# A change to a kernel

A Trainium2 kernel in raw Bass. Each change is traced through the code before it is run; then its result is given, and at the end why.

## The inputs

From the reference program:

~~~python
kernel_name = 'mk_lm_tower_d1_tok_ids2048_r4_417db0'
~~~

The reference program's inputs, by name, type and shape:

~~~text
x: int32 [32, 128]
L0_tok_weight: float32 [32000, 512]
L0_tok_lora_A: float32 [16, 32000]
L0_tok_lora_B: float32 [512, 16]
L0_tok_magnitude: float32 [512]
L0_attn_w_q: float32 [512, 512]
L0_attn_w_k: float32 [512, 512]
L0_attn_w_v: float32 [512, 512]
L0_attn_w_o: float32 [512, 512]
L0_ffn_Wr: float32 [8, 512]
L0_ffn_Wg: float32 [8, 352, 512]
L0_ffn_Wu: float32 [8, 352, 512]
L0_ffn_Wd: float32 [8, 512, 352]
L0_ffn_Wsg: float32 [704, 512]
L0_ffn_Wsu: float32 [704, 512]
L0_ffn_Wsd: float32 [512, 704]
~~~

## The kernel

This version passes the check below. Parts that the changes do not touch are left out, as marked.

~~~python
from contextlib import ExitStack
import concourse.bass as bass
from concourse import mybir
F32 = mybir.dt.float32
F32R = mybir.dt.float32r
BF16 = mybir.dt.bfloat16
I32 = mybir.dt.int32
U32 = mybir.dt.uint32
ALU = mybir.AluOpType
ACT = mybir.ActivationFunctionType
X_AXIS = mybir.AxisListType.X
P = 128
SEQS, T = 32, 128
D = 512
KT = D // P
HEADS, DH = 16, 32
GROUPS = P // DH
PER_GROUP = HEADS // GROUPS
VOCAB, RANK = 32000, 16
LORA_SCALE = 2.0
EXPERTS, TOP = 8, 2
LN_EPS = 1e-5
QUANT_MIN = 1e-5
QMAX = 127.0
ROUNDER = 1.5 * 2.0**23
CHUNK = 1000
CHUNKS = VOCAB // CHUNK
HALF = CHUNK // 2
SEQ_GROUP = 4
assert CHUNKS == SEQS
def after(eng, semaphore, value):
    if not isinstance(value, int) or value > 0:
        eng.wait_ge(semaphore, value)
def row(tile, i):
    return tile[:, bass.ds(i, 1), :].rearrange("p a d -> p (a d)")
def embed(nc, ids, table, table_t, lora_a, lora_a_t, lora_b_t, magnitude_t, attn_ws, H, wT, w_scale, S_bc, ident, ones):
    with ExitStack() as ctx:
        def sb(name, shape, dt=F32):
            return ctx.enter_context(nc.sbuf_tensor(name, shape, dt))
        def ps(name, shape):
            return ctx.enter_context(nc.psum_tensor(name, shape, F32))
        def sem(name):
            return ctx.enter_context(nc.semaphore(name))
# ... lines 44 to 107 left out
        def _(pool):
# ... lines 109 to 134 left out
            ahead = SEQ_GROUP + 2
# ... lines 136 to 145 left out
        def _(act):
# ... lines 147 to 150 left out
            for n in range(4):
                act.activation(wT[n][:, :, :], w_f[n], ACT.Abs, accum_out=w_sum[:, n:n + 1]).then_inc(w_abs, 1)
            act.wait_ge(b_in, 16 * 8)
            act.activation(b_split[:, :], b_f[:, :], ACT.Copy, scale=LORA_SCALE).then_inc(b_hi, 1)
            def high_part(c, g, q):
                act.wait_ge(a_in[q], (g + 1) * 32)
                after(act, normed, 2 * KT + (c - 3) * KT)
                act.activation(a_split[q][0:64, :], a_f[:, q, :], ACT.Copy).then_inc(a_hi, 1)
# ... lines 159 to 164 left out
            def copy_group(g):
                act.wait_ge(group_turned, g + 1)
                act.activation(a_group_t[:, :], turn_ps[:, 0:P], ACT.Copy).then_inc(group_copied, 1)
            def ternary(n):
                act.activation(w_f[n], w_f[n], ACT.Copy, bias=ROUNDER, scale=w_inv[:, n:n + 1]).then_inc(w_step, 1)
                act.wait_ge(w_step, n * 2 + 1)
                act.activation(wT[n][:, :, :], w_f[n], ACT.Sign, bias=minus_rounder[:, :]).then_inc(w_step, 1)
# ... lines 172 to 191 left out
        def _(dve):
# ... lines 193 to 200 left out
            dve.tensor_scalar(wrap[:, :], ids_f[:, :], 0.0, float(VOCAB), ALU.is_lt, ALU.mult).then_inc(ids_step, 1)
            dve.wait_ge(ids_step, 2)
            dve.tensor_tensor(ids_f[:, :], ids_f[:, :], wrap[:, :], ALU.add).then_inc(ids_step, 1)
# ... lines 204 to 208 left out
            dve.scalar_tensor_tensor(out=b_split[32:64, :], in0=b_f[32:64, :], scalar=LORA_SCALE, in1=b_split[32:64, :].bitcast(F32),
                                     op0=ALU.mult, op1=ALU.subtract).then_inc(b_lo, 1)
            def add_products(c, g, q, k):
# ... lines 212 to 215 left out
                dve.tensor_tensor(w, w, norm_ps[k % 2][:, :, 0:HALF], ALU.add).then_inc(added, 1)
            def add_part(c, q):
                dve.wait_ge(squared, 4 * KT + (c + 1) * KT)
                dve.wait_ge(part_added, c + 2)
                dve.tensor_tensor(total[:, :], total[:, :], part[:, q % 2, :], ALU.add).then_inc(part_added, 1)
            def group_rows(g):
# ... lines 222 to 224 left out
                dve.tensor_scalar(a_group[:, :].rearrange("p (s r) -> p s r", s=SEQ_GROUP), a_rows[:, bass.ds(g * SEQ_GROUP, SEQ_GROUP), :],
                                  LORA_SCALE, None, ALU.mult).then_inc(grouped, 1)
            def add_lora(i, j):
                dve.wait_ge(lora_done, i + 1)
                dve.tensor_tensor(row(H, i), row(H, i), lora_ps[j % 2][:, :], ALU.add).then_inc(lora_free, 1)
            def trip(g, first):
                for q in range(4):
                    c = g * 4 + q
                    for k in range(KT):
                        add_products(c, g, q, k)
                        if k == 1:
# ... lines 236 to 238 left out
                            elif not first:
# ... lines 240 to 246 left out
            dve.tensor_scalar(w_scale[:, :], misc_ps[:, 0:4], 1.0 / (D * D), QUANT_MIN, ALU.mult, ALU.max).then_inc(w_scaled, 1)
            dve.wait_ge(w_scaled, 1)
            dve.reciprocal(w_inv[:, :], w_scale[:, :]).then_inc(w_scaled, 1)
# ... lines 250 to 256 left out
            dve.tensor_tensor(col_scale[:, :], root[:, :], mag[:, :], ALU.mult).then_inc(scaled, 1)
            dve.wait_ge(scaled, 1)
            for k in range(KT):
                dve.tensor_scalar(diag[:, k, :], ident[:, :], col_scale[:, k:k + 1], None, ALU.mult).then_inc(diagonal, 1)
            add_lora(SEQS - 1, 3)
            dve.wait_ge(spread, 1)
            dve.tensor_copy(S_bc[:, :], misc_ps[:, :]).then_inc(norm_out, 1)
            dve.wait_ge(norm_out, 1)
        @block.tensor
        def _(pe):
# ... lines 267 to 270 left out
            def products(c, q, lora):
                pe.wait_ge(a_lo, 4 + c + 1)
                for k in range(KT):
                    pe.wait_ge(added, c * KT + k + 1)
                    for h in range(2):
                        mm = pe.matmul(norm_ps[k % 2][:, h, 0:HALF], b_split[:, k * P:(k + 1) * P],
                                       a_split[q][:, h * HALF:(h + 1) * HALF], start=True, stop=True)
                    mm.then_inc(normed, 1)
                    if k % 2 and lora:
                        lora_half(*lora, k // 2)
            def turn_group(g):
                pe.wait_ge(grouped, g + 1)
                pe.transpose(turn_ps[:, 0:P], a_group[:, :], ident[:, :]).then_inc(group_turned, 1)
            def lora_half(i, j, g, half):
# ... lines 285 to 287 left out
                at = slice(half * D // 2, (half + 1) * D // 2)
                mm = pe.matmul(lora_ps[j % 2][:, at], a_group_t[DH * j:DH * (j + 1), :], b_rep[DH * j:DH * (j + 1), at], start=True, stop=True)
                if half:
                    mm.then_inc(lora_done, 1)
# ... lines 292 to 303 left out
            for j in range(2, 4):
                for half in range(2):
                    lora_half(SEQS - 4 + j, j, trips - 1, half)
            for k in range(KT):
                pe.wait_ge(diagonal, k + 1)
                mm = pe.matmul(misc_ps[:, k * P:(k + 1) * P], ones[:, :], diag[:, k, :], start=(k == 0), stop=(k == KT - 1),
                               skip_group_check=True)
            mm.then_inc(spread, 1)
class Live:
    def __init__(self, step, odd, back):
        self.i = step - back
        self.b = (odd + back) % 2
        self.yes = not isinstance(self.i, int) or 0 <= self.i < SEQS
        self.next = self.i + 1
def attend(nc, packed, w_stage, router_t, x2_dram, x2T_dram, H, wT, w_scale, S_bc, ident, ones, gate_values, gate_experts):
    with ExitStack() as ctx:
        def sb(name, shape, dt=F32):
            return ctx.enter_context(nc.sbuf_tensor(name, shape, dt))
        def pair(name, shape, dt=F32):
            return [sb(f"{name}{i}", shape, dt) for i in range(2)]
        def ps(name, shape, dt=F32):
            return ctx.enter_context(nc.psum_tensor(name, shape, dt))
# ... lines 326 to 332 stand in the diff
        carried = sb("carried", [P, 6])
        carried_b = sb("carried_b", [P, 1])
        stats = sb("stats", [P, 6])
        moments = pair("moments", [P, 2])
        rstd = pair("rstd", [P, 2])
        y = pair("y", [P, D])
        absmax = sb("absmax", [P, 1])
        dequant = pair("dequant", [P, 1])
# ... lines 341 to 347 stand in the diff
        QT = pair("QT", [P, KT, T])
        K_T = pair("K_T", [P, KT, T])
        VX = pair("VX", [P, HEADS, DH + 1])
        neg_max = sb("neg_max", [P, HEADS])
        prob = sb("prob", [P, GROUPS, PER_GROUP * T])
        probT = sb("probT", [P, GROUPS, PER_GROUP * T])
        inv_sum = sb("inv_sum", [P, GROUPS, PER_GROUP])
        attn = sb("attn", [P, D])
        absmax2 = sb("absmax2", [P, 1])
        dequant2 = sb("dequant2", [P, 1])
# ... lines 358 to 364 stand in the diff
        rstd2 = sb("rstd2", [P, 2])
        x2 = pair("x2", [P, D])
        x2T = pair("x2T", [P, KT, T])
        neg_logit = sb("neg_logit", [P, 1])
        e_logit = sb("e_logit", [P, EXPERTS])
        e_sum = sb("e_sum", [P, 1])
        e_inv = sb("e_inv", [P, 1])
        gate = sb("gate", [P, EXPERTS])
        top_v = sb("top_v", [P, 8])
        top_i = sb("top_i", [P, 8], U32)
        S = ps("S", [P, GROUPS, 512])
# ... lines 376 to 403 stand in the diff
                for u in range(2):
                    run(pair_of_steps * 2 + (LOOP_FROM + u), (LOOP_FROM + u) % 2)
            for k in range(LOOP_TO, LAST + 1):
                run(k, k % 2)
        @block.sync
# ... lines 409 to 415 stand in the diff
                    sp.wait_ge(x2T_done, route.next)
                    sp.dma_start(x2T_dram[bass.ds(route.i, 1), :, :].rearrange("s p d -> (s p) d"),
                                 x2T[route.b][:, :, :].rearrange("p k t -> p (k t)")).then_inc(x2T_out[route.b], 16)
            steps(sp, body)
            sp.wait_ge(stage_in, 16)
            for b in range(2):
                sp.wait_ge(x2_out[b], 16 * SEQS // 2)
                sp.wait_ge(x2T_out[b], 16 * SEQS // 2)
        @block.gpsimd
        def _(pool):
            pool.memset(eps[:, :], LN_EPS).then_inc(const_made, 1)
# ... lines 427 to 438 stand in the diff
                    pool.tensor_tensor(diag[fit.b][:, :], ident[:, :], dequant[fit.b][:, 0:1].to_broadcast([P, P]), ALU.mult).then_inc(diag_done, 1)
                    pool.wait_ge(diag_done, fit.next)
                if norm.yes:
                    pool.wait_ge(moments_done, norm.next)
                    after(pool, y_done, norm.i)
                    pool.tensor_tensor(rstd[norm.b][:, 0:1], moments[norm.b][:, 1:2], eps[:, :], ALU.add).then_inc(eps_added, 1)
                    pool.wait_ge(eps_added, norm.next)
                    pool.tensor_tensor(rstd[norm.b][:, 1:2], rstd[norm.b][:, 0:1], minus_half[:, :], ALU.pow).then_inc(rstd_done, 1)
                    pool.wait_ge(rstd_done, norm.next)
                if out.yes:
                    pool.wait_ge(moments2_done, out.next)
                    pool.tensor_tensor(rstd2[:, 0:1], moments2[:, 1:2], eps[:, :], ALU.add).then_inc(eps2_added, 1)
                    pool.wait_ge(eps2_added, out.next)
# ... lines 452 to 461 stand in the diff
                    for m in range(PER_GROUP):
                        h = j * PER_GROUP + m
                        e = act.activation(prob[:, j, m * T:(m + 1) * T], S[:, j, m * T:(m + 1) * T], ACT.Exp, bias=neg_max[:, h:h + 1])
                    e.then_inc(exp_done, 1)
                def copy_probs(j):
# ... lines 467 to 514 stand in the diff
            steps(act, body)
        @block.vector
        def _(dve):
            dve.tensor_scalar(qk_scale[:, :], w_scale[:, 0:1], w_scale[:, 1:2], DH**-0.5, ALU.mult, ALU.mult).then_inc(dve_const, 1)
            dve.memset(carried_b[:, :], 0.0).then_inc(dve_const, 1)
            dve.wait_ge(dve_const, 2)
            carriers = (residual_done, stats2_done, rows_scaled, stats_done, gate_done, top_v_done)
            def carry(semaphore, value):
# ... lines 523 to 593 stand in the diff
                    dve.wait_ge(rstd_done, norm.next)
                    after(dve, z_done, norm.i - 1)
                    dve.tensor_scalar(y[norm.b][:, :], row(H, norm.i), moments[norm.b][:, 0:1], rstd[norm.b][:, 1:2], ALU.subtract, ALU.mult).then_inc(y_done, 1)
                if out.yes:
                    carry(stats2_done, out.next)
                    dve.bn_aggr(moments2[:, :], stats2[:, :]).then_inc(moments2_done, 1)
                if norm.yes:
                    dve.wait_ge(y_done, norm.next)
                    dve.tensor_reduce(absmax[:, :], y[norm.b][:, :], X_AXIS, ALU.max, apply_absolute_value=True).then_inc(absmax_done, 1)
                    dve.wait_ge(absmax_done, norm.next)
                    after(dve, diag_done, norm.i - 1)
# ... lines 605 to 614 stand in the diff
                    dve.wait_ge(e_inv_done, route.next)
                    dve.tensor_scalar(gate[:, :], e_logit[:, :], e_inv[:, 0:1], None, ALU.mult).then_inc(gate_done, 1)
                    carry(gate_done, route.next)
                    dve.max(top_v[:, :], gate[:, :]).then_inc(top_v_done, 1)
                    carry(top_v_done, route.next)
                    dve.max_index(top_i[:, :], top_v[:, :], gate[:, :]).then_inc(top_i_done, 1)
# ... lines 621 to 638 stand in the diff
                        mm = pe.transpose(bank[PROBS_BANK[j]][:, m * T:(m + 1) * T], prob[:, j, m * T:(m + 1) * T], ident[:, :])
                    mm.then_inc(prob_turned, 1)
                def heads(j):
                    pe.wait_ge(probT_done, score.i * GROUPS + j + 1)
                    for m in range(PER_GROUP):
# ... lines 644 to 667 stand in the diff
                    after(pe, attn_done, score.i)
                    for m in range(KT):
                        for j in range(GROUPS):
                            at = slice(DH * j, DH * (j + 1))
# ... lines 672 to 686 stand in the diff
                        pe.wait_ge(V_done, proj.next)
                    after(pe, e_done, route.i)
                    for k in range(KT):
# ... lines 690 to 700 stand in the diff
                        pe.wait_ge(K_scaled, proj.next)
# ... lines 702 to 712 stand in the diff
                        pe.wait_ge(K_scaled, proj.next)
# ... lines 714 to 723 stand in the diff
                    if route.yes:
                        pe.wait_ge(e_done, route.next)
# ... lines 726 to 731 stand in the diff
UP_COLS = KT * 2 * ROUTED_F
DOWN_COLS = len(F_TILES) * D
PACKED = UP_COLS + DOWN_COLS
PIECES = ((0, UP_COLS // 2), (UP_COLS // 2, UP_COLS), (UP_COLS, PACKED))
BLOCK = 2 * P
TOKENS = SEQS * T
SHARED_BLOCKS = TOKENS // BLOCK
ROUTED_BLOCKS = TOP * TOKENS // BLOCK + EXPERTS - 1
SLOT_TILES = ROUTED_BLOCKS * BLOCK // P
def experts(nc, packed, w_stage, x2_dram, x2T_dram, slot_token, y_dram, out, H, ident, ones, gate_values, gate_experts):
    with ExitStack() as ctx:
        def sb(name, shape, dt=F32):
            return ctx.enter_context(nc.sbuf_tensor(name, shape, dt))
        def ps(name, shape, dt=F32):
            return ctx.enter_context(nc.psum_tensor(name, shape, dt))
        def sem(name):
            return ctx.enter_context(nc.semaphore(name))
        w_hi = [sb(f"w_hi{i}", [P, PACKED], F32R) for i in range(2)]
        w_lo = [sb(f"w_lo{i}", [P, PACKED], F32R) for i in range(2)]
        xr = [sb(f"xr{i}", [P, 2, D]) for i in range(2)]
        xT_hi = [sb(f"xT_hi{i}", [P, KT, BLOCK], F32R) for i in range(2)]
# ... lines 753 to 757 left out
        y = sb("y_rows", [P, 2, D])
        comb = [sb(f"comb{i}", [P, TOP, D]) for i in range(2)]
# ... lines 760 to 768 left out
        E, SE = EXPERTS, EXPERTS * SEQS
# ... lines 770 to 772 left out
        before = early(comb[1], 0, E, SEQS)
# ... lines 774 to 814 left out
        def turned(odd, kind):
            return split(xT_ps) if kind == "B" else xr[odd][:, :, :].rearrange("p r (k t) -> p k r t", k=KT)
        def w_buffer(odd, kind):
            return (odd + 1) % 2 if kind == "B" else 0
        def each_block(eng, body, after_first=None, after_second=None):
            body(0, 0, "A", None, "A")
            if after_first:
                after_first()
            body(1, 1, "A", "A", "A")
            if after_second:
                after_second()
            with eng.Fori(0, (B_FROM - 4) // 2) as m:
                for u in range(2):
                    body(m * 2 + (2 + u), u, "A", "A", "A")
# ... lines 829 to 844 left out
        def _(sp):
# ... lines 846 to 849 left out
            def load_rows(n, odd, first):
                after(sp, xT_lo_done, n - 1)
                sp.dma_start(xr[odd][:, :, :], x2T_dram[bass.ds((n - first) * 2, 2), :, :].rearrange("s p d -> p s d")).then_inc(rows_in[odd], 16)
# ... lines 853 to 882 left out
            def store_out(i):
                sp.wait_ge(combined, (i + 1) * TOP)
                sp.dma_start(out[bass.ds(i, 1), :, :].rearrange("s p d -> (s p) d"), row(H, i)).then_inc(out_stored, 16)
# ... lines 886 to 890 left out
        def _(pool):
            pool.iota(expert_no, pattern=[[1, E], [0, SEQS]], base=0, channel_multiplier=0, allow_small_or_imprecise_dtypes=True).then_inc(made, 1)
            pool.iota(block_no, pattern=[[1, ROUTED_BLOCKS], [0, E]], base=0, channel_multiplier=0, allow_small_or_imprecise_dtypes=True).then_inc(made, 1)
            pool.iota(token_i[:, :], pattern=[[T, SEQS]], base=0, channel_multiplier=1).then_inc(made, 1)
# ... lines 895 to 925 left out
        def _(act):
# ... lines 927 to 944 left out
            def body(n, odd, kind, kind_before, kind_after):
                if kind_after:
                    turned_hi(n + 1, 1 - odd, kind_after)
                new = kind_after == "B" or (kind, kind_after) == ("B", "C")
                w = w_of(n + 1, kind_after) if new else None
                buffer = w_buffer(1 - odd, kind_after) if new else None
                if new:
                    act.wait_ge(up_done, n * 3)
                    weights_hi(w, 0, buffer)
                    weights_hi(w, 1, buffer)
                for j, (_, f) in enumerate(F_TILES):
                    act.wait_ge(up_done, n * 3 + j + 1)
                    after(act, h_done, (n - 1) * 3 + j + 1)
                    act.activation(act_g[0:f, j, :], up_ps[j][0:f, 0:BLOCK], ACT.Silu).then_inc(silu_done, 1)
                    act.wait_ge(h_done, n * 3 + j + 1)
                    after(act, down_done, (n - 1) * 2)
                    act.activation(h_hi[odd][0:f, j, :], h[0:f, j, :], ACT.Copy).then_inc(h_hi_done, 1)
                take_y(n - 1, kind_before)
                if new:
                    act.wait_ge(down_done, n * 2)
                    weights_hi(w, 2, buffer)
# ... lines 966 to 971 left out
        def _(dve):
# ... lines 973 to 1042 left out
            def body(n, odd, kind, kind_before, kind_after):
                if kind_after:
                    turned_lo(n + 1, 1 - odd, kind_after)
                new = kind_after == "B" or (kind, kind_after) == ("B", "C")
                w = w_of(n + 1, kind_after) if new else None
                buffer = w_buffer(1 - odd, kind_after) if new else None
                if new:
                    weights_lo(w, 0, buffer)
                    weights_lo(w, 1, buffer)
                for j, (_, f) in enumerate(F_TILES):
                    dve.wait_ge(silu_done, n * 3 + j + 1)
                    after(dve, h_lo_done, (n - 1) * 3 + j + 1)
                    dve.tensor_tensor(h[0:f, j, :], act_g[0:f, j, :], up_ps[j][0:f, BLOCK:2 * BLOCK], ALU.mult).then_inc(h_done, 1)
                    dve.wait_ge(h_hi_done, n * 3 + j + 1)
                    dve.tensor_tensor(h_lo[odd][0:f, j, :], h[0:f, j, :], h_hi[odd][0:f, j, :].bitcast(F32), ALU.subtract).then_inc(h_lo_done, 1)
                take_y(n - 1, kind_before)
                if new:
                    weights_lo(w, 2, buffer)
                if kind == "C" and kind_before == "C":
                    dve.wait_ge(y_taken, n * 2)
                    if not isinstance(n, int) or n > C_FROM + 1:
                        for r in range(2):
                            combine((n - (C_FROM + 1)) * 2 + r, r)
# ... lines 1066 to 1076 left out
        def _(pe):
# ... lines 1078 to 1087 left out
            def up(n, odd, w, buffer):
# ... lines 1089 to 1091 left out
                for j, (start, f) in enumerate(F_TILES):
                    after(pe, h_done, (n - 1) * 3 + j + 1)
                    for half in range(2):
                        for k in range(KT):
                            c = k * 2 * ROUTED_F + half * ROUTED_F + start
                            mm = three(up_ps[j][0:f, half * BLOCK:(half + 1) * BLOCK], w_hi[buffer][:, c:c + f], w_lo[buffer][:, c:c + f],
                                       xT_hi[odd][:, k, :], xT_lo[odd][:, k, :], k == 0, k == KT - 1)
                    mm.then_inc(up_done, 1)
            def down(n, odd, w, buffer):
                pe.wait_ge(h_lo_done, n * 3 + 3)
                pe.wait_ge(w_lo_done[2], w + 1)
                for r in range(2):
                    after(pe, y_taken, n * 2)
                    for j, (_, f) in enumerate(F_TILES):
                        c = UP_COLS + j * D
                        mm = three(down_ps[r][:, :], h_hi[odd][0:f, j, r * P:(r + 1) * P], h_lo[odd][0:f, j, r * P:(r + 1) * P],
                                   w_hi[buffer][0:f, c:c + D], w_lo[buffer][0:f, c:c + D], j == 0, j == 2)
                    mm.then_inc(down_done, 1)
            def body(n, odd, kind, kind_before, kind_after):
                if kind_after == "B":
                    turn(n + 1, 1 - odd)
                up(n, odd, w_of(n, kind), w_buffer(odd, kind))
                if kind_before:
                    down(n - 1, 1 - odd, w_of(n - 1, kind_before), w_buffer(1 - odd, kind_before))
            def turn(n, odd):
                pe.wait_ge(rows_gathered[odd], (n - B_FROM - odd) * 16 + 32)
                after(pe, xT_lo_done, n)
                for r in range(2):
                    for k in range(KT):
                        mm = pe.transpose(xT_ps[:, k, r * P:(r + 1) * P], xr[odd][:, r, k * P:(k + 1) * P], ident[:, :])
                mm.then_inc(x_turned, 1)
            each_block(pe, body, count_choices)
            down(N - 1, 0, LAST_W, 0)
def tower(nc, a, out):
    x2_dram = nc.dram_tensor("x2_rows", [TOKENS, D], F32, kind="Internal").ap()
    x2T_dram = nc.dram_tensor("x2_turned", [SEQS, P, D], F32, kind="Internal").ap()
    y_dram = nc.dram_tensor("slot_rows", [SLOT_TILES * P, D], F32, kind="Internal").ap()
    slot_token = nc.dram_tensor("slot_token", [SLOT_TILES * P, 1], I32, kind="Internal").ap()
    with ExitStack() as ctx:
        def sb(name, shape, dt=F32):
            return ctx.enter_context(nc.sbuf_tensor(name, shape, dt))
        H = sb("H", [P, SEQS, D])
        ident, ones = sb("ident", [P, P]), sb("ones", [P, P])
        gate_values, gate_experts = sb("gate_values", [P, SEQS, TOP]), sb("gate_experts", [P, SEQS, TOP])
        w_stage = sb("w_stage", [P, PACKED])
        with ExitStack() as attention:
            wT = [attention.enter_context(nc.sbuf_tensor(f"wT_{n}", [P, KT, D], BF16)) for n in "qkvo"]
            w_scale = attention.enter_context(nc.sbuf_tensor("w_scale", [P, 4], F32))
            S_bc = attention.enter_context(nc.sbuf_tensor("S_bc", [P, D], F32))
# ... lines 1141 to 1182 left out
~~~

## The check

Each version is built for the chip and then run in the instruction-level simulator with its race detector on. The run must end, and the outputs must be finite and agree with the reference within bounds. A version can fail by a data race, a semaphore race, a deadlock, NaN or inf, wrong values, a read of memory that it has not written, or a refusal by the build. The simulator fills memory that was never written with NaN and refuses most reads of bytes that still belong to an earlier tile. The race detector takes semaphore waits and drains, with what follows from them, as order. Queue order serves between TensorE's matmuls and transposes, except in the row-tile case below; on another engine it does not order a compute instruction's write after an earlier compute instruction's read, whatever the distance. It also counts as data races, when nothing orders them, two engines on one PSUM bank and 32-partition quadrant, reads included; two matmuls from different row tiles of one tiling mode into one bank and quadrant; and two Pool instructions in which different Q7 cores both read or both write the same 16 partitions, the cores being counted from each operand's start partition. A wait on an engine's compute instruction covers its earlier compute instructions. Most reads of SBUF or PSUM bytes last written under another tensor's name are refused, padding included.

## Change 1, to the kernel above

~~~diff
--- before.py
+++ after.py
@@ -326,7 +326,6 @@
         def sem(name):
             return ctx.enter_context(nc.semaphore(name))
         wr = sb("wr", [P, KT, EXPERTS])
-        ident_b = sb("ident_b", [P, P], BF16)
         eps = sb("eps", [P, 1])
         minus_half = sb("minus_half", [P, 1])
         qk_scale = sb("qk_scale", [P, 1])
@@ -341,7 +340,6 @@
         quant = pair("quant", [P, 1])
         v_scale = pair("v_scale", [P, 1])
         z = pair("z", [P, D])
-        xq = pair("xq", [P, D], BF16)
         xqT = pair("xqT", [P, KT, T], BF16)
         diag = pair("diag_t", [P, P])
         scale_bc = sb("scale_bc", [P, T])
@@ -358,7 +356,6 @@
         quant2 = sb("quant2", [P, 1])
         o_scale = sb("o_scale", [P, 1])
         z2 = sb("z2", [P, D])
-        aq = sb("aq", [P, D], BF16)
         aqT = sb("aqT", [P, KT, T], BF16)
         stats2 = sb("stats2", [P, 6])
         moments2 = sb("moments2", [P, 2])
@@ -376,28 +373,28 @@
         bank = [ps(f"bank{i}", [P, 512]) for i in range(4)]
         stage_in = sem("first_stage_in")
         w_in, const_made, dve_const = sem("wr_in"), sem("const_made"), sem("dve_const")
-        names = ("rows_scaled stats_done moments_done eps_added rstd_done y_done absmax_done dequant_done quant_done v_scaled z_done xq_done"
+        names = ("rows_scaled stats_done moments_done eps_added rstd_done y_done absmax_done dequant_done quant_done v_scaled z_done"
                  " diag_done xq_turned xqT_done spread_done scale_bc_done q_done QT_done k_done K_scaled v_done V_done"
                  " scores_done max_done exp_done prob_turned probT_done heads_done"
-                 " inv_done attn_done absmax2_done dequant2_done quant2_done o_scaled z2_done aq_done aq_turned aqT_done projected residual_done"
+                 " inv_done attn_done absmax2_done dequant2_done quant2_done o_scaled z2_done aq_turned aqT_done projected residual_done"
                  " stats2_done moments2_done eps2_added rstd2_done x2_done x2_turned x2T_done logits_done neg_logit_done e_done e_inv_done"
                  " gate_done top_v_done top_i_done gates_kept").split()
         s = {n: sem(n) for n in names}
         x2_out = [sem(f"x2_out{i}") for i in range(2)]
         x2T_out = [sem(f"x2T_out{i}") for i in range(2)]
-        (rows_scaled, stats_done, moments_done, eps_added, rstd_done, y_done, absmax_done, dequant_done, quant_done, v_scaled, z_done, xq_done,
+        (rows_scaled, stats_done, moments_done, eps_added, rstd_done, y_done, absmax_done, dequant_done, quant_done, v_scaled, z_done,
          diag_done, xq_turned, xqT_done, spread_done, scale_bc_done, q_done, QT_done, k_done, K_scaled, v_done, V_done,
          scores_done, max_done, exp_done, prob_turned, probT_done, heads_done,
-         inv_done, attn_done, absmax2_done, dequant2_done, quant2_done, o_scaled, z2_done, aq_done, aq_turned, aqT_done, projected, residual_done,
+         inv_done, attn_done, absmax2_done, dequant2_done, quant2_done, o_scaled, z2_done, aq_turned, aqT_done, projected, residual_done,
          stats2_done, moments2_done, eps2_added, rstd2_done, x2_done, x2_turned, x2T_done, logits_done, neg_logit_done, e_done, e_inv_done,
          gate_done, top_v_done, top_i_done, gates_kept) = s.values()
         block = ctx.enter_context(nc.Block())
-        FIRST, LAST = -2, SEQS + 2
-        LOOP_FROM, LOOP_TO = 6, SEQS - 2
+        FIRST, LAST = -3, SEQS + 2
+        LOOP_FROM, LOOP_TO = 6, SEQS - 4
         PROBS_BANK = (1, 0, 1, 2)
         def steps(eng, body):
             def run(k, odd):
-                body(Live(k, odd, -2), Live(k, odd, -1), Live(k, odd, 0), Live(k, odd, 1), Live(k, odd, 2), Live(k, odd, 3))
+                body(Live(k, odd, -3), Live(k, odd, -2), Live(k, odd, -1), Live(k, odd, 0), Live(k, odd, 1), Live(k, odd, 2), Live(k, odd, 3))
             for k in range(FIRST, LOOP_FROM):
                 run(k, k % 2)
             with eng.Fori(0, (LOOP_TO - LOOP_FROM) // 2) as pair_of_steps:
@@ -409,7 +406,7 @@
         def _(sp):
             sp.dma_start(w_stage[:, :], packed[EXPERTS]).then_inc(stage_in, 16)
             sp.dma_start(wr[:, :, :], router_t.rearrange("(k p) e -> p k e", p=P)).then_inc(w_in, 16)
-            def body(norm, fit, proj, score, out, route):
+            def body(ahead, norm, fit, proj, score, out, route):
                 if route.yes:
                     sp.wait_ge(x2_done, route.next)
                     sp.dma_start(x2_dram[bass.ds(route.i * T, T), :], x2[route.b][:, :]).then_inc(x2_out[route.b], 16)
@@ -427,12 +424,8 @@
             pool.memset(minus_half[:, :], -0.5).then_inc(const_made, 1)
             for b in range(2):
                 pool.memset(VX[b][:, :, DH:DH + 1], 1.0).then_inc(const_made, 1)
-            pool.tensor_copy(ident_b[:, :], ident[:, :]).then_inc(const_made, 1)
-            pool.wait_ge(const_made, 5)
-            def body(norm, fit, proj, score, out, route):
-                if norm.yes:
-                    pool.tensor_tensor(row(H, norm.i), row(H, norm.i), S_bc[:, :], ALU.mult).then_inc(rows_scaled, 1)
-                    pool.wait_ge(rows_scaled, norm.next)
+            pool.wait_ge(const_made, 4)
+            def body(ahead, norm, fit, proj, score, out, route):
                 if fit.yes:
                     pool.wait_ge(dequant_done, fit.next)
                     after(pool, spread_done, fit.i - 1)
@@ -452,10 +445,15 @@
                     after(pool, x2_done, out.i)
                     pool.tensor_tensor(rstd2[:, 1:2], rstd2[:, 0:1], minus_half[:, :], ALU.pow).then_inc(rstd2_done, 1)
                     pool.wait_ge(rstd2_done, out.next)
+                if ahead.yes:
+                    if out.yes:
+                        pool.wait_ge(x2_done, out.next)
+                    pool.tensor_tensor(row(H, ahead.i), row(H, ahead.i), S_bc[:, :], ALU.mult).then_inc(rows_scaled, 1)
+                    pool.wait_ge(rows_scaled, ahead.next)
             steps(pool, body)
         @block.scalar
         def _(act):
-            def body(norm, fit, proj, score, out, route):
+            def body(ahead, norm, fit, proj, score, out, route):
                 def exponentials(j):
                     act.wait_ge(max_done, score.i * GROUPS + j + 1)
                     after(act, prob_turned, score.i * GROUPS)
@@ -467,48 +465,48 @@
                     act.wait_ge(prob_turned, score.i * GROUPS + j + 1)
                     after(act, heads_done, score.i * GROUPS)
                     act.activation(probT[:, j, :], bank[PROBS_BANK[j]][:, :], ACT.Copy).then_inc(probT_done, 1)
-                if fit.yes:
-                    act.wait_ge(quant_done, fit.next)
-                    after(act, xq_done, fit.i - 1)
-                    act.activation(z[fit.b][:, :], y[fit.b][:, :], ACT.Copy, bias=ROUNDER, scale=quant[fit.b][:, 0:1]).then_inc(z_done, 1)
-                if route.yes:
-                    act.wait_ge(x2_turned, route.next)
-                    after(act, logits_done, route.i)
-                    after(act, x2T_out[route.b], (route.i // 2) * 16 if isinstance(route.i, int) else (route.i - route.b) * 8)
-                    act.activation(x2T[route.b][:, :, :], bank[1][:, :].rearrange("p (k t) -> p k t", k=KT), ACT.Copy).then_inc(x2T_done, 1)
                 if proj.yes:
                     act.wait_ge(v_done, proj.next)
                     act.wait_ge(v_scaled, proj.next)
                     after(act, heads_done, (proj.i - 1) * GROUPS)
                     act.activation(VX[proj.b][:, :, 0:DH], bank[3][:, :].rearrange("p (h d) -> p h d", h=HEADS), ACT.Copy,
                                    scale=v_scale[proj.b][:, 0:1]).then_inc(V_done, 1)
+                if fit.yes:
+                    act.wait_ge(quant_done, fit.next)
+                    after(act, xq_turned, fit.i - 1)
+                    act.activation(z[fit.b][:, :], y[fit.b][:, :], ACT.Copy, bias=ROUNDER, scale=quant[fit.b][:, 0:1]).then_inc(z_done, 1)
                 if out.yes:
                     act.wait_ge(quant2_done, out.next)
-                    after(act, aq_done, out.i)
+                    after(act, aq_turned, out.i)
                     act.activation(z2[:, :], attn[:, :], ACT.Copy, bias=ROUNDER, scale=quant2[:, 0:1]).then_inc(z2_done, 1)
+                if route.yes:
+                    act.wait_ge(x2_turned, route.next)
+                    after(act, logits_done, route.i)
+                    after(act, x2T_out[route.b], (route.i // 2) * 16 if isinstance(route.i, int) else (route.i - route.b) * 8)
+                    act.activation(x2T[route.b][:, :, :], bank[1][:, :].rearrange("p (k t) -> p k t", k=KT), ACT.Copy).then_inc(x2T_done, 1)
                 if score.yes:
                     exponentials(0)
-                    exponentials(1)
                 if out.yes:
                     act.wait_ge(aq_turned, out.next)
                     after(act, projected, out.i)
-                    act.activation(aqT[:, :, :], bank[0].bitcast(BF16)[:, 0:D].rearrange("p (k t) -> p k t", k=KT), ACT.Copy).then_inc(aqT_done, 1)
+                    act.activation(aqT[:, :, :], bank[0][:, :].rearrange("p (k t) -> p k t", k=KT), ACT.Copy, bias=-ROUNDER).then_inc(aqT_done, 1)
                 if score.yes:
+                    exponentials(1)
                     copy_probs(0)
                     exponentials(2)
                     copy_probs(1)
                     exponentials(3)
+                    copy_probs(2)
                 if route.yes:
                     act.wait_ge(neg_logit_done, route.next)
                     after(act, gate_done, route.i)
                     act.activation(e_logit[:, :], bank[3][:, 0:EXPERTS], ACT.Exp, bias=neg_logit[:, 0:1], accum_out=e_sum[:, 0:1]).then_inc(e_done, 1)
                 if score.yes:
-                    copy_probs(2)
                     copy_probs(3)
                 if fit.yes:
                     act.wait_ge(xq_turned, fit.next)
-                    after(act, v_done, fit.i - 1)
-                    act.activation(xqT[fit.b][:, :, :], bank[0].bitcast(BF16)[:, 0:D].rearrange("p (k t) -> p k t", k=KT), ACT.Copy).then_inc(xqT_done, 1)
+                    after(act, k_done, fit.i - 1)
+                    act.activation(xqT[fit.b][:, :, :], bank[0][:, :].rearrange("p (k t) -> p k t", k=KT), ACT.Copy, bias=-ROUNDER).then_inc(xqT_done, 1)
                     act.wait_ge(spread_done, fit.next)
                     after(act, K_scaled, fit.i)
                     act.activation(scale_bc[:, :], bank[3][:, 0:T], ACT.Copy).then_inc(scale_bc_done, 1)
@@ -523,71 +521,48 @@
                 c = carriers.index(semaphore)
                 dve.wait_ge(semaphore, value)
                 dve.tensor_copy(carried[:, c:c + 1], carried_b[:, :])
-            def body(norm, fit, proj, score, out, route):
+            def body(ahead, norm, fit, proj, score, out, route):
                 def row_maxima(j):
                     dve.wait_ge(scores_done, score.i * GROUPS + j + 1)
                     dve.tensor_reduce(neg_max[:, j * PER_GROUP:(j + 1) * PER_GROUP], S[:, j, :].rearrange("p (m t) -> p m t", m=PER_GROUP),
                                       X_AXIS, ALU.max, negate=True).then_inc(max_done, 1)
                 if out.yes:
-                    dve.wait_ge(heads_done, out.next * GROUPS)
-                    summed = S[:, :, 0:PER_GROUP * (DH + 1)].rearrange("p j (m d) -> p j m d", m=PER_GROUP)
-                    dve.reciprocal(inv_sum[:, :, :], summed[:, :, :, DH]).then_inc(inv_done, 1)
-                    dve.wait_ge(inv_done, out.next)
-                    after(dve, z2_done, out.i)
-                    heads = attn[:, :].rearrange("p (j m d) -> p j m d", j=GROUPS, m=PER_GROUP)
-                    dve.tensor_tensor(heads, summed[:, :, :, 0:DH], inv_sum[:, :, :].unsqueeze(3).to_broadcast([P, GROUPS, PER_GROUP, DH]),
-                                      ALU.mult).then_inc(attn_done, 1)
+                    dve.wait_ge(attn_done, out.next)
+                    dve.tensor_reduce(absmax2[:, :], attn[:, :], X_AXIS, ALU.max, apply_absolute_value=True).then_inc(absmax2_done, 1)
+                    dve.wait_ge(absmax2_done, out.next)
+                    dve.tensor_scalar(dequant2[:, :], absmax2[:, :], QUANT_MIN, 1.0 / QMAX, ALU.max, ALU.mult).then_inc(dequant2_done, 1)
+                    dve.wait_ge(dequant2_done, out.next)
+                    dve.reciprocal(quant2[:, :], dequant2[:, :]).then_inc(quant2_done, 1)
+                    after(dve, residual_done, out.i)
+                    dve.tensor_scalar(o_scale[:, :], dequant2[:, :], w_scale[:, 3:4], None, ALU.mult).then_inc(o_scaled, 1)
                 bc = scale_bc[:, :].unsqueeze(1).to_broadcast([P, KT, T])
                 if proj.yes:
                     dve.wait_ge(scale_bc_done, proj.next)
                     dve.wait_ge(q_done, proj.next)
                     dve.scalar_tensor_tensor(out=QT[proj.b][:, :, :], in0=bank[0][:, :].rearrange("p (k t) -> p k t", k=KT), scalar=qk_scale[:, 0:1],
                                              in1=bc, op0=ALU.mult, op1=ALU.mult).then_inc(QT_done, 1)
-                if out.yes:
-                    dve.wait_ge(attn_done, out.next)
-                    dve.tensor_reduce(absmax2[:, :], attn[:, :], X_AXIS, ALU.max, apply_absolute_value=True).then_inc(absmax2_done, 1)
-                if out.yes:
-                    dve.wait_ge(absmax2_done, out.next)
-                    dve.tensor_scalar(dequant2[:, :], absmax2[:, :], QUANT_MIN, 1.0 / QMAX, ALU.max, ALU.mult).then_inc(dequant2_done, 1)
-                if out.yes:
-                    dve.wait_ge(dequant2_done, out.next)
-                    dve.reciprocal(quant2[:, :], dequant2[:, :]).then_inc(quant2_done, 1)
-                    after(dve, residual_done, out.i)
-                    dve.tensor_scalar(o_scale[:, :], dequant2[:, :], w_scale[:, 3:4], None, ALU.mult).then_inc(o_scaled, 1)
+                if score.yes:
+                    row_maxima(0)
+                    row_maxima(1)
+                if norm.yes:
+                    carry(rows_scaled, norm.next)
+                    dve.bn_stats(stats[:, :], row(H, norm.i)).then_inc(stats_done, 1)
                 if proj.yes:
                     dve.wait_ge(k_done, proj.next)
                     dve.tensor_tensor(K_T[proj.b][:, :, :], bank[2][:, :].rearrange("p (k t) -> p k t", k=KT), bc, ALU.mult).then_inc(K_scaled, 1)
-                if score.yes:
-                    row_maxima(0)
-                if score.yes:
-                    row_maxima(1)
-                if out.yes:
-                    dve.wait_ge(z2_done, out.next)
-                    dve.tensor_scalar(aq[:, :], z2[:, :], -ROUNDER, None, ALU.add).then_inc(aq_done, 1)
+                if route.yes:
+                    dve.wait_ge(logits_done, route.next)
+                    dve.tensor_reduce(neg_logit[:, :], bank[3][:, 0:EXPERTS], X_AXIS, ALU.max, negate=True).then_inc(neg_logit_done, 1)
                 if score.yes:
                     row_maxima(2)
                     row_maxima(3)
                 if norm.yes:
-                    carry(rows_scaled, norm.next)
-                    dve.bn_stats(stats[:, :], row(H, norm.i)).then_inc(stats_done, 1)
-                if route.yes:
-                    dve.wait_ge(logits_done, route.next)
-                    dve.tensor_reduce(neg_logit[:, :], bank[3][:, 0:EXPERTS], X_AXIS, ALU.max, negate=True).then_inc(neg_logit_done, 1)
-                if norm.yes:
                     carry(stats_done, norm.next)
                     dve.bn_aggr(moments[norm.b][:, :], stats[:, :]).then_inc(moments_done, 1)
-                if fit.yes:
-                    dve.wait_ge(z_done, fit.next)
-                    after(dve, xq_turned, fit.i - 1)
-                    dve.tensor_scalar(xq[fit.b][:, :], z[fit.b][:, :], -ROUNDER, None, ALU.add).then_inc(xq_done, 1)
-                    dve.wait_ge(dequant_done, fit.next)
-                    after(dve, V_done, fit.i - 1)
-                    dve.tensor_scalar(v_scale[fit.b][:, :], dequant[fit.b][:, :], w_scale[:, 2:3], None, ALU.mult).then_inc(v_scaled, 1)
                 if out.yes:
                     dve.wait_ge(projected, out.next)
                     dve.scalar_tensor_tensor(out=row(H, out.i), in0=bank[2][:, :], scalar=o_scale[:, 0:1], in1=row(H, out.i),
                                              op0=ALU.mult, op1=ALU.add).then_inc(residual_done, 1)
-                if out.yes:
                     carry(residual_done, out.next)
                     dve.bn_stats(stats2[:, :], row(H, out.i)).then_inc(stats2_done, 1)
                 if norm.yes:
@@ -605,10 +580,10 @@
                     dve.tensor_scalar(dequant[norm.b][:, :], absmax[:, :], QUANT_MIN, 1.0 / QMAX, ALU.max, ALU.mult).then_inc(dequant_done, 1)
                     dve.wait_ge(dequant_done, norm.next)
                     dve.reciprocal(quant[norm.b][:, :], dequant[norm.b][:, :]).then_inc(quant_done, 1)
-                if out.yes:
-                    dve.wait_ge(rstd2_done, out.next)
-                    after(dve, x2_out[out.b], (out.i // 2) * 16 if isinstance(out.i, int) else (out.i - out.b) * 8)
-                    dve.tensor_scalar(x2[out.b][:, :], row(H, out.i), moments2[:, 0:1], rstd2[:, 1:2], ALU.subtract, ALU.mult).then_inc(x2_done, 1)
+                if fit.yes:
+                    dve.wait_ge(dequant_done, fit.next)
+                    after(dve, V_done, fit.i - 1)
+                    dve.tensor_scalar(v_scale[fit.b][:, :], dequant[fit.b][:, :], w_scale[:, 2:3], None, ALU.mult).then_inc(v_scaled, 1)
                 if route.yes:
                     dve.wait_ge(e_done, route.next)
                     dve.reciprocal(e_inv[:, :], e_sum[:, :]).then_inc(e_inv_done, 1)
@@ -621,18 +596,30 @@
                     dve.tensor_scalar(row(gate_values, route.i), top_v[:, 0:TOP], 1.0, None, ALU.mult).then_inc(gates_kept, 1)
                     dve.wait_ge(top_i_done, route.next)
                     dve.tensor_scalar(row(gate_experts, route.i), top_i[:, 0:TOP], 1.0, None, ALU.mult).then_inc(gates_kept, 1)
+                if out.yes:
+                    dve.wait_ge(rstd2_done, out.next)
+                    after(dve, x2_out[out.b], (out.i // 2) * 16 if isinstance(out.i, int) else (out.i - out.b) * 8)
+                    dve.tensor_scalar(x2[out.b][:, :], row(H, out.i), moments2[:, 0:1], rstd2[:, 1:2], ALU.subtract, ALU.mult).then_inc(x2_done, 1)
+                if score.yes:
+                    dve.wait_ge(heads_done, score.next * GROUPS)
+                    summed = S[:, :, 0:PER_GROUP * (DH + 1)].rearrange("p j (m d) -> p j m d", m=PER_GROUP)
+                    dve.reciprocal(inv_sum[:, :, :], summed[:, :, :, DH]).then_inc(inv_done, 1)
+                    dve.wait_ge(inv_done, score.next)
+                    after(dve, z2_done, score.i)
+                    heads = attn[:, :].rearrange("p (j m d) -> p j m d", j=GROUPS, m=PER_GROUP)
+                    dve.tensor_tensor(heads, summed[:, :, :, 0:DH], inv_sum[:, :, :].unsqueeze(3).to_broadcast([P, GROUPS, PER_GROUP, DH]),
+                                      ALU.mult).then_inc(attn_done, 1)
             steps(dve, body)
             dve.wait_ge(gates_kept, 2 * SEQS)
         @block.tensor
         def _(pe):
-            pe.wait_ge(const_made, 5)
+            pe.wait_ge(const_made, 4)
             pe.wait_ge(w_in, 16)
-            T1, X2T_BANK, Q_BANK, V_BANK = 0, 1, 2, 3
             def turn(to, tile, identity):
                 for k in range(KT):
                     mm = pe.transpose(to[:, k * T:(k + 1) * T], tile[:, k * P:(k + 1) * P], identity[:, :])
                 return mm
-            def body(norm, fit, proj, score, out, route):
+            def body(ahead, norm, fit, proj, score, out, route):
                 def turn_probs(j):
                     pe.wait_ge(exp_done, score.i * GROUPS + j + 1)
                     for m in range(PER_GROUP):
@@ -644,24 +631,15 @@
                         mm = pe.matmul(S[:, j, m * (DH + 1):(m + 1) * (DH + 1)], probT[:, j, m * T:(m + 1) * T],
                                        VX[score.b][:, j * PER_GROUP + m, :], start=True, stop=True)
                     mm.then_inc(heads_done, 1)
+                def project(which, to, done):
+                    for m in range(KT):
+                        for k in range(KT):
+                            mm = pe.matmul(bank[to][:, m * T:(m + 1) * T], wT[which][:, k, m * P:(m + 1) * P], xqT[proj.b][:, k, :],
+                                           start=(k == 0), stop=(k == KT - 1))
+                    mm.then_inc(done, 1)
                 if proj.yes:
                     pe.wait_ge(xqT_done, proj.next)
-                    after(pe, probT_done, score.i * GROUPS)
-                    after(pe, K_scaled, proj.i)
-                    for which, to, done in ((0, 0, q_done), (1, 2, k_done)):
-                        for m in range(KT):
-                            for k in range(KT):
-                                mm = pe.matmul(bank[to][:, m * T:(m + 1) * T], wT[which][:, k, m * P:(m + 1) * P], xqT[proj.b][:, k, :],
-                                               start=(k == 0), stop=(k == KT - 1))
-                        mm.then_inc(done, 1)
-                if route.yes:
-                    pe.wait_ge(x2_done, route.next)
-                    turn(bank[1], x2[route.b], ident).then_inc(x2_turned, 1)
-                if proj.yes:
-                    pe.wait_ge(scale_bc_done, proj.next)
-                    for k in range(KT):
-                        mm = pe.matmul(bank[3][:, :], xqT[proj.b][:, k, :], wT[2][:, k, :], start=(k == 0), stop=(k == KT - 1))
-                    mm.then_inc(v_done, 1)
+                    project(0, 0, q_done)
                 if score.yes:
                     pe.wait_ge(QT_done, score.next)
                     pe.wait_ge(K_scaled, score.next)
@@ -672,15 +650,16 @@
                             mm = pe.matmul(S[:, j, m * T:(m + 1) * T], QT[score.b][at, m, :], K_T[score.b][at, m, :], start=True, stop=True)
                             if m == KT - 1:
                                 mm.then_inc(scores_done, 1)
+                if route.yes:
+                    pe.wait_ge(x2_done, route.next)
+                    turn(bank[1], x2[route.b], ident).then_inc(x2_turned, 1)
                 if out.yes:
-                    pe.wait_ge(aq_done, out.next)
+                    pe.wait_ge(z2_done, out.next)
                     if proj.yes:
                         pe.wait_ge(QT_done, proj.next)
-                    turn(bank[0].bitcast(BF16), aq, ident_b).then_inc(aq_turned, 1)
-                if score.yes:
-                    if route.yes:
-                        pe.wait_ge(x2T_done, route.next)
-                    turn_probs(0)
+                    turn(bank[0], z2, ident).then_inc(aq_turned, 1)
+                if proj.yes:
+                    project(1, 2, k_done)
                 if route.yes:
                     pe.wait_ge(x2T_done, route.next)
                     if proj.yes:
@@ -690,11 +669,7 @@
                         mm = pe.matmul(bank[3][:, 0:EXPERTS], x2T[route.b][:, k, :], wr[:, k, :], start=(k == 0), stop=(k == KT - 1))
                     mm.then_inc(logits_done, 1)
                 if score.yes:
-                    if out.yes:
-                        pe.wait_ge(aqT_done, out.next)
-                    elif proj.yes:
-                        pe.wait_ge(QT_done, proj.next)
-                    turn_probs(1)
+                    turn_probs(0)
                 if out.yes:
                     pe.wait_ge(aqT_done, out.next)
                     if proj.yes:
@@ -702,11 +677,18 @@
                     for k in range(KT):
                         mm = pe.matmul(bank[2][:, :], aqT[:, k, :], wT[3][:, k, :], start=(k == 0), stop=(k == KT - 1))
                     mm.then_inc(projected, 1)
+                if proj.yes and not out.yes:
+                    pe.wait_ge(QT_done, proj.next)
                 if score.yes:
+                    turn_probs(1)
                     pe.wait_ge(V_done, score.next)
                     heads(0)
                     turn_probs(2)
                     heads(1)
+                if fit.yes:
+                    pe.wait_ge(z_done, fit.next)
+                    turn(bank[0], z[fit.b], ident).then_inc(xq_turned, 1)
+                if score.yes:
                     if out.yes:
                         pe.wait_ge(residual_done, out.next)
                     elif proj.yes:
@@ -714,10 +696,6 @@
                     turn_probs(3)
                     heads(2)
                 if fit.yes:
-                    pe.wait_ge(xq_done, fit.next)
-                    if proj.yes:
-                        pe.wait_ge(QT_done, proj.next)
-                    turn(bank[0].bitcast(BF16), xq[fit.b], ident_b).then_inc(xq_turned, 1)
                     pe.wait_ge(diag_done, fit.next)
                     if proj.yes:
                         pe.wait_ge(V_done, proj.next)
@@ -726,6 +704,12 @@
                     pe.matmul(bank[3][:, 0:T], ones[:, :], diag[fit.b][:, :], start=True, stop=True).then_inc(spread_done, 1)
                 if score.yes:
                     heads(3)
+                if fit.yes:
+                    pe.wait_ge(xqT_done, fit.next)
+                    pe.wait_ge(scale_bc_done, fit.next)
+                    for k in range(KT):
+                        mm = pe.matmul(bank[3][:, :], xqT[fit.b][:, k, :], wT[2][:, k, :], start=(k == 0), stop=(k == KT - 1))
+                    mm.then_inc(v_done, 1)
             steps(pe, body)
 ROUTED_F = 352
 F_TILES = ((0, 128), (128, 128), (256, 96))
~~~

### Trace

1. The hunks in order.
- Allocation: `ident_b`, `xq` and `aq` (BF16) go.
- Semaphores: `xq_done` and `aq_done` go. `FIRST` is -3, `LOOP_TO` is SEQS-4, and `body` gains `ahead` (back -3).
- SP: signature only.
- Pool: the `const_made` count is 4, and the S_bc scaling of H moves from `norm` to `ahead` at the body's end.
- ACT: reordered. `aqT` and `xqT` now read bank 0 as F32 with `bias=-ROUNDER`; `xqT` is gated by `k_done`.
- DVE: the subtractions go, the attn division moves to `score` at the end, and other blocks are reordered.
- PE: order is Q, scores, x2 turn, z2 turn into bank 0, K, logits, probs; V moves to `fit` at the end. The waits on `probT_done` and `K_scaled` before Q and K go.

2. Trip bounds. At k=-3, odd is 1, so `ahead` has i=0 and b=(1-3)%2=0. Unrolled k runs -3..5, the loop 6..27 (11 pairs), the tail 28..34. In the loop `ahead.i` is at most 27+3=30 and `route.i` at least 3, so treating symbolic indices as live is right. Row 31 is scaled at k=28; route 31 runs at k=34. Increments to `const_made` are eps, minus_half and two VX: 4, matching both waits.

3. Does the F32 route give the same numbers? z is ROUNDER+q, an fp32 integer. `turn(bank[0], z[fit.b], ident)` is fp32 in, fp32 out, 4×128 columns, 2 KiB, exactly one bank. The PSUM page of the Trainium skill says a transpose writes the input dtype uncast. The Copy subtracts ROUNDER in one fp32 fma, leaving q with |q|≤127, exact in BF16. ACT reads PSUM and writes SBUF, which is legal, and an immediate bias on Copy is the form z already uses.

4. Bank 0 at middle trip k=10. Q(10) waits `xqT_done` 11, so ACT's read of z-turn 10 is over, as are the earlier ACT probability copies. DVE reads Q and increments `QT_done`; PE waits that before the z2 turn. ACT reads it, and PE waits `aqT_done` before `projected`, thus before `turn_probs(1)`. `heads(1)` waits for ACT's probability copy, then z turns. At k=0, with neither score nor out, could the z turn hit DVE's read of Q(0)? `if proj.yes and not out.yes: pe.wait_ge(QT_done, proj.next)` stops it. At k=32 `proj` is gone, and the previous user was turn_probs(1) of k=31, whose copy heads(1) awaited.

5. Bank 2. K(10) follows turn_probs(3) of k=9; heads(3) there waited on `probT_done`, replacing the removed wait. K(1), at k=1, follows K(0) with no probabilities between, but the scores before it wait `K_scaled` for score 0, i.e. 1. `projected` waits `K_scaled` for the current projection, and turn_probs(3) waits `residual_done` or, without out, `K_scaled`. All readers are ordered.

6. Bank 3. The spread waits `V_done` and, with route, `e_done`. V then waits `scale_bc_done`, so ACT has finished bank 3's spread. ACT reads V first thing next step, and logits wait `V_done` for `proj.next`. DVE's neg_logit read precedes ACT's exp through `neg_logit_done`. At k=32 logits lack the `V_done` wait, but V 31 was awaited at k=31 by the route-29 guard's `proj.yes` branch (route is in fact 28 there). Ordered either way.

7. Bank 1 and S. The x2 turn is followed by logits, which wait `x2T_done`, so the wait removed before turn_probs(0) is replaced. turn_probs(2) follows heads(0); the next x2 turn follows heads(2). The S scores wait `attn_done` ≥ score.i, which the division of score.i-1 supplies at the previous step's end. That division waits for all four heads.

8. SBUF reuse. `xqT[b]` of index i overwrites i-2, whose V was issued at step i-3 and K at i-2; `k_done` ≥ i-1 covers both since PE's V precedes. `z[b]` waits `xq_turned` ≥ i-1, covering turn i-2. z2 waits `aq_turned` ≥ out.i. attn waits `z2_done` ≥ score.i, covering z2 of score.i-1; its absmax read is covered by DVE's own `absmax2_done` wait. quant2's overwrite follows that z2 too. `inv_sum` is rewritten after the `attn_done` wait at the next step's head. VX waits heads (proj.i-1)*4, and `v_scale` waits `V_done`.

9. DVE writes after DVE reads, where queue order does not serve. `top_v` is rewritten one step later, after `carry(gate_done, ...)`; that wait covers all DVE work before this step's gate, including the previous gates. stats is protected through `rstd_done`, moments2 and `x2` by later waits; x2's PE reader i-2 is covered by `logits_done` in the preceding step.

10. H scaling. Pool at step k scales row k+3; DVE at k+1 waits `rows_scaled` for norm.next = k+4, which that instruction raises. Other rows are in use meanwhile, so no overlap. Pool's wait on `x2_done` out.next depends on DVE's x2, which needs `rstd2_done`, raised earlier in Pool's same body. No loop.

11. Is there a cycle among ACT, DVE and PE? PE: Q, scores, x2 turn need only the previous step. z2 needs quant2, at DVE's head. The z2 turn needs QT, ready after Q. exponentials(0) needs maxima 0, before K_T on DVE. K needs no later item; logits need x2T, which ACT issues before exponentials. exponentials(2) needs row_maxima(2), behind logits and K_T, both earlier on PE than turn_probs(0). copy_probs(1) needs `projected`, which needs aqT, already issued. turn_probs(3) needs residual, on DVE behind maxima 3 and moments only. The spread needs e, which ACT issues after copy_probs(2). heads(3) needs copy_probs(3), before xqT; V needs xqT, whose z turn is earlier on PE. DVE's closing heads wait follows x2. No cycle.

12. First and last trips: k=-1 turns z 0, spreads and computes V 0 with no proj; Pool's diag has dequant from k=-2. At k=33 out 31 uses attn from k=32; at k=34 route 31 has x2 from k=33. DVE's final 64 gates are met.

13. No fault was found. The riskiest new access is V into bank 3 in the fit phase, closed by `pe.wait_ge(scale_bc_done, fit.next)` and the spread's earlier `V_done` and `e_done` waits. The residue is the exactness of the fp32 transpose of ROUNDER+q, supported by the uncast rule. Forecast: the version should pass.

Verdict before the run: it passes the check (chance of passing: 88 in 100).

### Result

The version failed with a data race.

~~~text
RaceCondition: Single-core race (core 0)
READ(o_scale) without proper synchronization with prior op WRITE(o_scale) which is DVE instruction #1348, but this READ is only synchronized with DVE instructions through #1347.
Prior Instruction I-3244 : DVE TensorScalarPtr wait:S[residual_done]>=31 out=[dt.float32@o_scale_set:[[1, 128], [1, 1]]] in=[dt.float32@dequant2_set:[[1, 128], [1, 1]], dt.float32@w_scale_set+3:[[4, 128], [1, 1]]] op0=AluOpType.mult reverse0=False op1=AluOpType.bypass reverse1=False apply_transpose=False is_tensor_scalar_addr=False is_scalar_tensor_tensor=False is_tensor_tensor_scan=False negate_second_output=False  update:S[o_scaled]++1
Current Instruction I-3248 : DVE TensorScalarPtr wait:S[projected]>=32 out=[dt.float32@H_set+15872:[[16384, 128], [1, 512]]] in=[dt.float32@bank2_set:[[512, 128], [1, 512]], dt.float32@o_scale_set:[[1, 128], [1, 1]], dt.float32@H_set+15872:[[16384, 128], [1, 512]]] op0=AluOpType.mult reverse0=False op1=AluOpType.add reverse1=False apply_transpose=False is_tensor_scalar_addr=False is_scalar_tensor_tensor=True is_tensor_tensor_scan=False negate_second_output=False  update:S[residual_done]++1
~~~

## Trying a fix

The message names a DVE read-after-write: I-3248, the residual (wait `projected` >= 32, H offset 15872 = 31*512), reads `o_scale` written by I-3244, DVE #1348; order reaches only #1347, the `quant2` reciprocal. This is out 31, k=33. `projected` follows ACT's z2, which waits `quant2_done`, raised just before `o_scale` is written. Through k=32, `turn_probs(0)` also waits for an exp after DVE's later row maxima, covering `o_scale`; at k=33 score is absent. Formerly PE waited `aq_done`, raised by a DVE subtraction after `o_scale`; deleting `aq` removed that cover. The repair must order the write itself: `o_scaled` already counts it once per out, so a wait beside the read serves every trip and keeps z2 early. Other printed DVE scalars, `v_scale` and `e_inv` included, have waits.

~~~diff
--- before.py
+++ after.py
@@ -561,4 +561,5 @@
                     dve.bn_aggr(moments[norm.b][:, :], stats[:, :]).then_inc(moments_done, 1)
                 if out.yes:
+                    dve.wait_ge(o_scaled, out.next)
                     dve.wait_ge(projected, out.next)
                     dve.scalar_tensor_tensor(out=row(H, out.i), in0=bank[2][:, :], scalar=o_scale[:, 0:1], in1=row(H, out.i),
~~~

`o_scaled` reaches `out.next` exactly when the current `o_scale` write finishes, so the read is ordered at k=33 and on every other trip. The producer stands earlier on DVE and depends on nothing after it, so no deadlock or new space arises. Rewrites stay guarded by `residual_done`. The remaining risk is a fault in the last step, k=34, or in the expert phase, which this stop hid; the tail guards recounted above appear complete. Chance of passing: 90 in 100.

The patched version passed the check.

The pass confirms that the missing order was from the `o_scale` write to the residual's read; the patched version was not run on a chip. The added wait cures the fault, beside order that the earlier trips already had, and gives up no part of the change. Writing `o_scale` before the `quant2` reciprocal, still after the `residual_done` wait, would be another place, since `quant2_done` would then cover it; that was not run.

## Why change 1 failed

The rule comes from the check's description and the message: a DVE read of an earlier DVE result needs a semaphore path from that write or a drain, and queue order gives none. Before the change `aq_done`, raised after the `o_scale` write and awaited by PE, gave that path on every trip.

On a chip harm is unlikely (not run). The Trainium skill's VectorE page measured stale `[P,1]` scalars on back-to-back ops, gone with one intervening DVE op; here the `neg_logit` reduction intervenes. The page still reports AWS's compiler as requiring a semaphore.

The trace in hindsight. No step followed `o_scale` from write to read. Step 9 limited itself to "DVE writes after DVE reads" and left reads after writes unexamined. Step 1 recorded "the subtractions go", yet later steps treated the removed `aq` block only as arithmetic and a bank 0 matter, not as the DVE increment that `pe.wait_ge(aq_done, out.next)` relied on.

Step 5's "`projected` waits `K_scaled` for the current projection" holds for bank 2, but it gives `o_scale` no cover on the last trips. The wait stands under `if proj.yes:`, so it is absent at k=32 and k=33. Step 12 reached k=33 but checked only that `attn` came from k=32.

Listing the current trip's waits on DVE that lead to `projected` at k=33 would have left `quant2_done` alone, and shown that `o_scaled` was raised with no printed wait on it. Step 6's "route-29 guard" is a slip: at k=31 the route index is 28, as its own parenthesis says; the `V_done` conclusion stands.

To carry over. When a change deletes an instruction on a same-engine chain, list the earlier writes that its increment covered, and retrace each later read of them on every trip, the drain trips included, where waits under `if proj.yes:` and `if score.yes:` vanish.
